# A change to a kernel

A Trainium2 kernel in raw Bass. Each change is traced through the code before it is run; then its result is given, and at the end why.

## The kernel

This version passes the check below. Parts that the changes do not touch are left out, as marked.

~~~python
from contextlib import ExitStack
import concourse.bass as bass
from concourse import mybir
F32 = mybir.dt.float32
BF16 = mybir.dt.bfloat16
F16 = mybir.dt.float16
F32R = mybir.dt.float32r
I32 = mybir.dt.int32
ACT = mybir.ActivationFunctionType
ALU = mybir.AluOpType
AX = mybir.AxisListType
ds = bass.ds
P = 128
D = 64
B, S = 64, 256
TOKENS = B * S
TILES = TOKENS // P
TPB = S // P
BIG = 1e30
def bc(ap, axis, n):
    shape = list(ap.shape)
    shape.insert(axis, n)
    return ap.unsqueeze(axis).broadcast_to(shape)
# ... lines 24 to 26 left out
def chain(eng, sem, i=0, per=0, base=0):
    n = [0]
    def link(ins):
        n[0] += 1
        ins.then_inc(sem, 1)
        eng.wait_ge(sem, base + i * per + n[0])
    link.count = n
    return link
class Stage:
    def __init__(self, nc, name):
        self.nc, self.name = nc, name
# ... lines 38 to 41 left out
    def sb(self, name, shape, dt=F32):
        return self.ctx.enter_context(self.nc.sbuf_tensor(f"{self.name}_{name}", shape, dt))
    def ps(self, name, shape, dt=F32):
        return self.ctx.enter_context(self.nc.psum_tensor(f"{self.name}_{name}", shape, dt))
    def sem(self, name):
        s = self.nc.alloc_semaphore(f"{self.name}_{name}")
        self.sems.append(s)
        return s
# ... lines 50 to 57 left out
        made = st.sem("made")
# ... lines 59 to 90 left out
        scale = st.sb("scale", [D, 1])
# ... lines 92 to 96 left out
        parts = st.sb("parts", [P, NG, 3, D], BF16)
        lane_in = st.sb("lane_in", [P, 2])
        sel = st.sb("sel", [6, NG, P], BF16)
        spread = st.sb("spread", [P, 2, NG, 512], BF16)
        hot = st.sb("hot", [P, 2, NG, 512], BF16)
        bias = st.sb("bias", [P, D])
# ... lines 103 to 105 left out
        cleared, loaded, own = st.sem("cleared"), st.sem("loaded"), st.sem("vec_own")
        ids_in, ids_cast = st.sem("ids_in"), st.sem("ids_cast")
        sel_ready = st.sem("sel_ready")
        pe_prep, prep_read = st.sem("pe_prep"), st.sem("prep_read")
        abs_sum, weff = st.sem("abs_sum"), st.sem("weff")
        spread_full, spread_moved, hot_full, z_full, z_read, parts_ready = (
            st.sem(n) for n in ("spread_full", "spread_moved", "hot_full", "z_full", "z_read", "parts_ready"))
# ... lines 113 to 116 left out
            def _(sp):
                sp.dma_start(w[:], W).then_inc(loaded, 16)
                sp.dma_start(bias[:], b.partition_broadcast(P)).then_inc(loaded, 16)
                sp.wait_ge(cleared, 1)
                for n, grp in enumerate(groups):
                    for m, k in enumerate(grp):
                        sp.dma_start(eg[64 * m:64 * m + V[k], n, EMB * k:EMB * (k + 1)], tables[k]).then_inc(loaded, 16)
# ... lines 124 to 253 left out
        mean, var, std, rstd, gap = (st.sb(n, [P, TILES]) for n in ("mean", "var", "std", "rstd", "gap"))
# ... lines 255 to 258 left out
        params, own = st.sem("params"), st.sem("vec_own")
        var_ready, std_ready = st.sem("var_ready"), st.sem("std_ready")
        normed, turned, evacuated, kept = (st.sem(n) for n in ("normed", "turned", "evacuated", "kept"))
# ... lines 262 to 266 left out
                def _(sp):
                    for c in range(2 * NI):
                        sp.wait_ge(evacuated, 4 + 2 * (c + 1))
                        s = slice(c * HT * P, (c + 1) * HT * P)
                        sp.dma_start(g.XT[D:P, s], g.XT[0:D, s]).then_inc(doubled_in, 16)
                    sp.wait_ge(doubled_in, 16 * 2 * NI)
# ... lines 273 to 371 left out
    ones = doubled or constant
# ... lines 373 to 376 left out
        mean, var, std, rstd, shift, gap = (st.sb(n, [P, TILES]) for n in ("mean", "var", "std", "rstd", "shift", "gap"))
# ... lines 378 to 380 left out
        params, own, ones_made, pool_own = (st.sem(n) for n in ("params", "vec_own", "ones_made", "pool_own"))
        var_ready, std_ready, scaled = st.sem("var_ready"), st.sem("std_ready"), st.sem("scaled")
# ... lines 383 to 562 left out
    rev = st.sb("rev", [n, E])
    v1, v2, r, w1, w2 = (st.sb(x, [n, N]) for x in ("v1", "v2", "r", "w1", "w2"))
    made = st.sem("rev_made")
# ... lines 566 to 593 left out
def route(nc, g, name, Wr, br, E, ahead, probs=False):
    with Stage(nc, name) as st:
        lg, gt = st.sb("L", [P, TILES, E]), st.sb("G", [P, TILES, E])
        L, G = lg[:], gt[:]
        w = st.sb("w", [P, E])
        bias = st.sb("bias", [P, E])
# ... lines 600 to 603 left out
        loaded, own, part_full = st.sem("loaded"), st.sem("vec_own"), st.sem("part_full")
        if probs:
            rsum, mx = st.sb("rsum", [P, TILES]), st.sb("mx", [P, TILES])
            shifted, exped = st.sem("shifted"), st.sem("exped")
        hot, tmp = g.X[:, :, 0:E], g.X[:, :, E:2 * E]
        gates = GateSplit(nc, g, st, E, tmp)
# ... lines 610 to 612 left out
            def _(sp):
                sp.dma_start(w[0:D, :], Wr).then_inc(loaded, 16)
                sp.dma_start(w[D:P, :], Wr).then_inc(loaded, 16)
                sp.dma_start(bias[:], br.partition_broadcast(P)).then_inc(loaded, 16)
                ahead.sync(sp)
# ... lines 618 to 650 left out
            def _(pool):
                parts["pool"](pool)
                gates.gpsimd()
                ahead.gpsimd(pool)
            @block.scalar
            def _(act):
                if probs:
                    act.wait_ge(shifted, 1)
                    nc.scalar.activation(L, L, ACT.Exp).then_inc(exped, 1)
                else:
                    parts["act"](act)
                gates.scalar(act)
class GateSplit:
    def __init__(self, nc, g, st, E, scratch):
        self.nc, self.g, self.E = nc, g, E
        self.g3 = g.GT[:, TOKENS // 2:].rearrange("p (t c) -> p t c", c=D)
        self.rest = scratch
        self.pt = [st.ps(f"gt{k}", [P, 8 * P], BF16) for k in range(2)]
        self.split, self.turned, self.moved, self.zeroed = (
            st.sem(n) for n in ("gates_split", "gates_turned", "gates_moved", "gates_zeroed"))
    def gpsimd(self):
        self.nc.gpsimd.memset(self.g.GT[:, TOKENS // 2:].bitcast(F32), 0.0).then_inc(self.zeroed, 1)
    def vector(self, eng, link, G):
        v, E = self.nc.vector, self.E
# ... lines 675 to 690 left out
    def scalar(self, act):
        for c in range(TILES // 16):
            act.wait_ge(self.turned, c + 1)
            self.nc.scalar.copy(self.g.GT[:, c * 8 * P:(c + 1) * 8 * P], self.pt[c % 2][:]).then_inc(self.moved, 1)
def ratio_steps(nc, v, link, st, L, G, E, hot, tmp):
    N = L.shape[1]
    rev = st.sb("rev", [P, E])
    best, r, total = (st.sb(x, [P, N]) for x in ("best", "r", "total"))
    made = st.sem("rev_made")
    v.wait_ge(made, 1)
    for turn in range(2):
# ... lines 702 to 720 left out
class ExpertTables:
    def __init__(self, nc, st, W1, W2, b1=None, b2=None, Wg=None):
        E, _, F = W1.shape
        self.nc, self.E, self.F, self.gated = nc, E, F, Wg is not None
# ... lines 725 to 727 left out
        self.w2 = st.sb("w2", [F, E, D])
        self.b1s, self.b2f = (None, None) if self.gated else (st.sb("b1", [F, E]), st.sb("b2f", [P, D]))
        self.pick = st.sb("pick", [P, E, P], BF16)
        self.loaded, self.cleared, self.picked = st.sem("loaded"), st.sem("cleared"), st.sem("picked")
        self.LOADS = 5 if self.gated else 10
    def sync(self, sp):
        W1, W2, b1, b2, Wg = self.sources
        E, halves, loaded = self.E, (slice(0, D), slice(D, P)), self.loaded
        for half in halves:
# ... lines 737 to 754 left out
        done = 0
        for base in (0, D):
# ... lines 757 to 761 left out
def experts(nc, g, name, tables, target=None, hide=0, measure=False):
    E, F, gated = tables.E, tables.F, tables.gated
    U = 512
    NB = TOKENS // (2 * U)
    NU = NB * E
    SLOTS = 1 if gated else 2
    w1, wg, w2, b1s, b2f, pick, LOADS = (tables.w1, tables.wg, tables.w2, tables.b1s, tables.b2f, tables.pick, tables.LOADS)
    loaded, picked = tables.loaded, tables.picked
    halves = [slice(0, D), slice(D, P)]
    with Stage(nc, name) as st:
# ... lines 772 to 775 left out
        hid = st.sb("hid", [F, 2, 2, U])
        yT = st.sb("yT", [P, U])
        hp = [st.ps(f"hp{s}", [F, 2, U]) for s in range(SLOTS)]
        h2 = st.ps("h2", [F, 2, U]) if gated else None
        gp = st.ps("gp", [F, 2, U])
        yp = st.ps("yp", [P, U])
        yt = st.ps("yt", [P, U])
        own = st.sem("vec_own")
        hp_full, h2_full, gp_full, act_done, product_ready, hid_full, hid_used = (
            st.sem(n) for n in ("hp_full", "h2_full", "gp_full", "act_done", "product_ready", "hid_full", "hid_used"))
        y_moved, y_turned, y_added, b2_ready = (st.sem(n) for n in ("y_moved", "y_turned", "y_added", "b2_ready"))
        with nc.Block() as block:
            @block.sync
            def _(sp):
                for _ in range(hide):
                    g.order.sync(sp)
            @block.tensor
            def _(pe):
# ... lines 794 to 797 left out
                def hidden(u, w, bank):
                    i, e = divmod(u, E)
                    for odd, half in enumerate(halves):
                        m = nc.tensor.matmul(bank[:, odd, :], w[half, e, :], g.XT[half, i * U:(i + 1) * U], start=True, stop=True)
                    return m
# ... lines 803 to 831 left out
                def turn_back(i):
# ... lines 833 to 856 left out
            def _(act):
                act.wait_ge(loaded, 16 * LOADS)
                def move_y(i):
                    act.wait_ge(hid_used, (i + 1) * E)
                    if i:
                        act.wait_ge(y_turned, i)
                    nc.scalar.copy(yT[:], yp[:]).then_inc(y_moved, 1)
                for u in range(NU):
                    i, e = divmod(u, E)
                    act.wait_ge(hp_full, u + 1)
                    if u >= 2:
                        act.wait_ge(hid_full, u - 1)
                    if gated:
                        nc.scalar.activation(act_out[:, u % 2], hp[u % SLOTS][:], ACT.Silu).then_inc(act_done, 1)
                    else:
                        nc.scalar.activation(act_out[:, u % 2], hp[u % SLOTS][:], ACT.Gelu, bias=b1s[:, e:e + 1]).then_inc(act_done, 1)
# ... lines 873 to 876 left out
            def _(v):
                link = chain(v, own)
                v.wait_ge(loaded, 16 * LOADS)
                if not gated:
                    nc.vector.tensor_copy(b2s[0][:], b2f[:]).then_inc(b2_ready, 1)
                    v.wait_ge(b2_ready, 1)
                    link(nc.vector.tensor_tensor(rest[:], b2f[:], b2s[0][:], ALU.subtract))
                    nc.vector.tensor_copy(b2s[1][:], rest[:]).then_inc(b2_ready, 1)
                    v.wait_ge(b2_ready, 2)
                    link(nc.vector.tensor_tensor(rest[:], rest[:], b2s[1][:], ALU.subtract))
                    nc.vector.tensor_copy(b2s[2][:], rest[:]).then_inc(b2_ready, 1)
                def add(i):
                    v.wait_ge(y_turned, i + 1)
                    h = target[:, 8 * i:8 * i + 8, :].rearrange("p t d -> p (t d)")
                    nc.vector.tensor_tensor(h, h, yt[:], ALU.add).then_inc(y_added, 1)
                def moments(i):
                    v.wait_ge(y_added, i + 1)
# ... lines 894 to 896 left out
                for u in range(NU):
# ... lines 898 to 906 left out
                    nc.vector.tensor_tensor(hid[:, u % 2], act_out[:, u % 2], gp[:], ALU.mult).then_inc(hid_full, 1)
# ... lines 908 to 917 left out
def allocate(nc, ctx):
    g = Shared()
    def sb(name, shape, dt=F32):
        return ctx.enter_context(nc.sbuf_tensor(name, shape, dt))
    g.H = sb("H", [P, TILES, D])
    g.X = sb("X", [P, TILES, D])
    g.part_room = nc.alloc_sbuf_tensor_at("part_room", [P, TOKENS // 4], F32R, offset=nc.sbuf_base - TOKENS * D * 4 // P)
    g.XT = sb("XT", [P, TOKENS])
    g.GT = sb("GT", [P, TOKENS], BF16)
    g.hot_room = nc.alloc_sbuf_tensor_at("hot_room", [P, 4 * 1024], F32R, offset=nc.sbuf_base - 2 * TOKENS + 12 * 1024)
    g.ident, g.ones = sb("ident", [P, P]), sb("ones", [P, P])
    g.identb = sb("identb", [P, P], BF16)
    g.stats = sb("stats", [P, TILES, 6])
    g.eps, g.lane = sb("eps", [P, 1]), sb("lane", [P, 1])
    return g
def store(nc, g, out):
    with Stage(nc, "store") as st:
        stored = st.sem("stored")
        o = out.rearrange("b (j p) d -> p (b j) d", p=P)
        with nc.Block() as block:
            @block.sync
            def _(sp):
                for q in range(4):
# ... lines 941 to 947 stand in the diff
    with Stage(nc, "attx") as kept:
        xs = kept.sb("xs", [P, TILES, W])
        layernorm(nc, g, "ln_a0", g.H, keep=xs[:, :, 0:D], transposed=True, packed=True,
                  room=g.X[:, 0:TILES // 4, :].rearrange("p (k t) d -> p k t d", k=2))
        with Stage(nc, "atta") as st:
            wq, wk = st.sb("wq", [D, 2, D]), st.sb("wk", [D, D])
            M = st.sb("M", [P, 2, D])
            tT = st.sb("tT", [P, 2, S])
            prob, probT = (g.X[:].rearrange("p t d -> p (t d)")[:, n * 2 * TPB * S:(n + 1) * 2 * TPB * S].rearrange(
                "p (k a s) -> p k a s", k=2, a=TPB) for n in range(2))
            mx, nm = st.sb("mx", [P, 2, TPB]), st.sb("nm", [P, 2, TPB])
            rr = st.sb("rr", [P, 2, TPB])
            s_p = [st.ps(f"s_p{k}", [P, TPB, 512]) for k in range(2)]
            t_p = st.ps("t_p", [P, TPB, 512])
            pt, op = st.ps("pt", [P, TPB, S]), st.ps("op", [P, 512])
# ... lines 963 to 966 left out
            sums = op[:, 0:TPB * W].rearrange("p (a c) -> p a c", c=W)
            def score_region(b):
                return s_p[b % 2][:, :, 0:S].rearrange("p a (q k) -> p a q k", q=TPB)
            with nc.Block() as block:
                @block.sync
                def _(sp):
# ... lines 973 to 978 stand in the diff
                def _(pool):
                    nc.gpsimd.memset(xs[:, :, D:W], 1.0).then_inc(ones_set, 1)
                @block.tensor
                def _(pe):
                    pe.wait_ge(loaded, 48)
                    nc.tensor.matmul(op[:, 0:D], wq[:].rearrange("e n d -> e (n d)"), wk[:], start=True, stop=True).then_inc(M_made, 1)
                    pe.wait_ge(M_ready, 2)
                    pe.wait_ge(ones_set, 1)
                    def half_x(b, a):
                        return g.XT[halves[a], b * P:(b + 1) * P]
# ... lines 989 to 1004 left out
                    def turn(b):
# ... lines 1006 to 1085 left out
def attn2(nc, g, q, I):
    turned_norm(nc, g, "ln_ac", g.H, doubled=True)
    HEADS = 8
    HP = HEADS // 2
    NB = 4
    scale = float((D / HEADS) ** -0.5)
    halves = [slice(0, D), slice(D, P)]
    with Stage(nc, "attc") as st:
# ... lines 1094 to 1106 left out
        mx, nm, rs, lnv, r = (st.sb(n, [P, 2, 2, HP, TPB]) for n in ("mx", "nm", "rs", "lnv", "r"))
# ... lines 1108 to 1112 left out
        op, small = st.ps("op", [P, 512]), st.ps("small", [P, 512])
# ... lines 1114 to 1343 left out
                def add(b):
                    v.wait_ge(o_turned, b + 1)
                    h = g.H[:, b * TPB:(b + 1) * TPB, :].rearrange("p a d -> p (a d)")
                    vec.tensor_tensor(h, h, ott, ALU.add).then_inc(h_added, 1)
# ... lines 1348 to 1375 left out
def attn1(nc, g, I):
    turned_norm(nc, g, "ln_attb", g.H, constant=True)
    HEADS, DH, NEIGHBOURS = 8, 8, 31
    SETS, GROUPS, ROWS = 2, 4, 32
    NB = 4
    AHEAD = 2
    ONES = 2 * DH
    scale = float(DH ** -0.5)
    halves = [slice(0, D), slice(D, P)]
    lanes = [slice(ROWS * c, ROWS * c + ROWS) for c in range(GROUPS)]
    with Stage(nc, "attb") as st:
        w, first_row, bias = st.sb("w", [P, 3 * D]), st.sb("first_row", [P, 3 * D]), st.sb("bias", [P, 3 * D])
# ... lines 1388 to 1396 left out
        mx = st.sb("mx", [P, 2, 2, SETS, GROUPS])
        rows = st.sb("rows", [2 * HEADS, 2, P])
        total, o = st.sb("total", [P, 2, P]), st.sb("o", [P, 2, 2, P])
        oT = st.sb("oT", [P, 2, S])
        r1, r2 = st.ps("r1", [P, GROUPS, 512]), st.ps("r2", [P, GROUPS, 512])
        scores_p = r1[:].rearrange("p c (u s k) -> p c u s k", u=2, s=SETS)
        turned_p = r2[:].rearrange("p c (u s k) -> p c u s k", u=2, s=SETS)
# ... lines 1404 to 1601 left out
                def add(b):
                    if b % 8 == 0:
                        v.wait_ge(biased, b // 8 + 1)
                    h = g.H[:, b * TPB:(b + 1) * TPB, :].rearrange("p a d -> p (a d)")
                    return vec.tensor_tensor(h, h, add_p, ALU.add)
# ... lines 1607 to 1623 left out
def attn3(nc, g, I):
    turned_norm(nc, g, "ln_attd", g.H, known=True)
    HEADS, DH = 8, 8
    SETS, GROUPS, ROWS = 2, 4, 32
    NB = 4
    halves = [slice(0, D), slice(D, P)]
    lanes = [slice(ROWS * c, ROWS * c + ROWS) for c in range(GROUPS)]
    with Stage(nc, "attd") as st:
        w = st.sb("w", [P, 3 * D])
        both = st.sb("both", [P, 3 * D])
# ... lines 1634 to 1648 left out
        r1, r2 = st.ps("r1", [P, GROUPS, 512]), st.ps("r2", [P, GROUPS, 512])
# ... lines 1650 to 1659 left out
        LOADS = 16 * 4 + 16 * HEADS
        with nc.Block() as block:
# ... lines 1662 to 1673 left out
            def _(pool):
# ... lines 1675 to 1680 left out
                nc.gpsimd.affine_select(out=decay[:], in_=decay[:], compare_op=ALU.is_ge, fill=0.0, base=0,
                                        pattern=[[0, GROUPS], [0, SETS], [1, P]], channel_multiplier=-1).then_inc(decay_ready, 1)
# ... lines 1683 to 1755 left out
            def _(act):
# ... lines 1757 to 1770 left out
                m.then_inc(exped, 1)
                nc.scalar.activation(kdec[:], tmp8[:], ACT.Exp).then_inc(exped, 1)
                for s in range(SETS):
                    m = nc.scalar.activation(qdec[:, s, :], pos[:], ACT.Exp, scale=nslope_p[:, s:s + 1])
                m.then_inc(exped, 1)
# ... lines 1776 to 1781 left out
            def _(v):
# ... lines 1783 to 1794 left out
                vec.tensor_copy(both[halves[1], 2 * D:3 * D], w[halves[1], 2 * D:3 * D]).then_inc(ready, 1)
                vec.tensor_scalar(nslope[:], nslope[:], -1.0, None, ALU.mult).then_inc(tabs, 1)
                v.wait_ge(made, 3)
# ... lines 1798 to 1803 left out
                vec.reduce_sum(nslope_p[:], mine[:], AX.X).then_inc(tabs, 1)
                v.wait_ge(exped, 3)
# ... lines 1806 to 1820 left out
                def add(b):
                    if b % 8 == 0:
                        v.wait_ge(biased, b // 8 + 1)
                    h = g.H[:, b * TPB:(b + 1) * TPB, :].rearrange("p a d -> p (a d)")
                    return vec.tensor_tensor(h, h, add_p, ALU.add)
# ... lines 1826 to 1830 left out
                def decay_queries(b):
                    v.wait_ge(qk_moved, b + 1)
                    vec.tensor_tensor(qd[:, b % NB], q[:, b % NB, :, P:S], qdec[:], ALU.mult).then_inc(qd_ready, 1)
                for i in range(-1, B + 2):
# ... lines 1835 to 1839 left out
                    if 0 <= i < B:
                        m = move_state(i)
                    if 0 <= i - 2 < B:
                        m = add(i - 2)
                    m.then_inc(misc_read, 1)
                    if i + 1 < B:
                        decay_queries(i + 1)
# ... lines 1847 to 1933 stand in the diff
ROW = EDGES // P
KEY_BASE = 0x20000000
NODE_BITS = 14
LOW = TOKENS - 1
SAMPLES = 32
HIDDEN = {'atta': 64, 'expa': 128, 'attb': 64, 'expb': 125}
class EdgeOrder:
    def __init__(self, nc, g, q, st):
        self.nc, self.g, self.q = nc, g, q
        rooms = [g.XT[:, TOKENS // 2 + n * ROW:TOKENS // 2 + (n + 1) * ROW] for n in range(3)]
        self.bufs, self.other = rooms[0:2], rooms[2]
        self.plus, self.minus, self.turn = st.sb("plus", [P, 8]), st.sb("minus", [P, 8]), st.sb("turn", [P, 6])
        self.lane_i, self.bits = st.sb("lane_i", [P, 1], I32), st.sb("bits", [P, 1], I32)
        self.node, self.lane, self.block, self.start = (st.sb(n, [P, TILES]) for n in ("node", "lane", "block", "start"))
        self.index = st.sb("index", [P, TILES], I32)
        self.stepped, self.loaded, self.signs_own = st.sem("stepped"), st.sem("edges_in"), st.sem("signs_own")
        self.swapped = [st.sem(f"swapped{h}") for h in range(2)]
        self.gathered = [st.sem(f"gathered{k}") for k in range(2)]
# ... lines 1952 to 1975 left out
        self.at = {"vector": 0, "sync": 0}
# ... lines 1977 to 1986 left out
    def load(self, sp, edges):
        rows = edges.rearrange("two (p f) -> two p f", p=P)
        sp.dma_start(self.bufs[0].bitcast(I32), rows[0]).then_inc(self.loaded, 16)
        sp.dma_start(self.other.bitcast(I32), rows[1]).then_inc(self.loaded, 16)
    def signs(self, v):
        vec = self.nc.vector
        link = chain(v, self.signs_own)
# ... lines 1994 to 2002 left out
        vec, n = self.nc.vector, self.at["vector"]
# ... lines 2004 to 2062 left out
    def search(self, pool):
        gp, g = self.nc.gpsimd, self.g
        C = 16
        chunks = TILES // C
        done = [0]
# ... lines 2068 to 2074 left out
        def look(table, width, turn, counts):
            rooms = [x[:, 0:C * width].rearrange("p (c w) -> p c w", w=width) for x in places]
            def fetch(n):
                for c in range(n * C, (n + 1) * C):
                    gp.indirect_dma_start(out=rooms[n % 2][:, c - n * C, :], out_offset=None, in_=table,
                                          in_offset=bass.IndirectOffsetOnAxis(ap=self.index[:, c:c + 1], axis=0)
# ... lines 2081 to 2109 left out
TAB = CH + HEADS2
ST = 2 * HEADS2 + CH
class Gat:
    def __init__(self, nc, g, ctx):
        def sb(name, shape, dt=F32):
            return ctx.enter_context(nc.sbuf_tensor("gat_" + name, shape, dt))
# ... lines 2116 to 2132 left out
        self.table = ctx.enter_context(nc.sbuf_tensor("gat_table", [P, TILES, TAB], F32))
# ... lines 2134 to 2142 left out
        parts = st.sb("parts", [P, 2])
        count, hot, tri = st.sb("count", [P, P]), st.sb("hot", [P, 2, P]), st.sb("tri", [P, P])
        iota = st.sb("iota", [P, P])
        tot, ones = st.sb("tot", [P, TILES]), st.sb("ones", [P, TILES])
        count_p, sums_p = st.ps("count_p", [P, P]), st.ps("sums_p", [P, 2, TILES])
        made, own, floats, sampled, hot_ready, counted, copied, summed = (
            st.sem(n) for n in ("made", "vec_own", "floats", "sampled", "hot_ready", "counted", "copied", "summed"))
# ... lines 2150 to 2152 left out
            def _(pool):
                nc.gpsimd.iota(iota[:], pattern=[[1, P]], base=0, channel_multiplier=0,
                               allow_small_or_imprecise_dtypes=True).then_inc(made, 1)
                nc.gpsimd.memset(tri[:], 1.0).then_inc(made, 1)
                pool.wait_ge(made, 2)
                nc.gpsimd.affine_select(out=tri[:], in_=tri[:], compare_op=ALU.is_gt, fill=0.0, base=0,
                                        pattern=[[1, P]], channel_multiplier=-1).then_inc(made, 1)
            @block.sync
            def _(sp):
                sp.dma_start(q.t_keys, keys).then_inc(order.stored, 16)
                sp.wait_ge(floats, 1)
                sp.dma_start(q.t_blocks.rearrange("(p n) w -> p (n w)", p=P), spare).then_inc(order.stored, 16)
                sp.wait_ge(sampled, 1)
                sp.dma_start(q.t_samples, samples[:]).then_inc(order.stored, 16)
            @block.tensor
            def _(pe):
                pe.wait_ge(hot_ready, 2)
                nc.tensor.matmul(count_p[:], hot[:, 0, :], hot[:, 1, :], start=True, stop=True).then_inc(counted, 1)
                pe.wait_ge(copied, 1)
                pe.wait_ge(made, 3)
                nc.tensor.matmul(sums_p[:, 0, :], g.ones[:], count[:], start=True, stop=True)
                nc.tensor.matmul(sums_p[:, 1, :], tri[:], count[:], start=True, stop=True).then_inc(summed, 1)
# ... lines 2175 to 2206 left out
        own, shift_ready, shifted, ends_ready, ends_out = (
            st.sem(n) for n in ("vec_own", "shift_ready", "shifted", "ends_ready", "ends_out"))
# ... lines 2209 to 2211 left out
            def _(sp):
                sp.wait_ge(ends_ready, 1)
                with nc.allow_non_contiguous_dma(reason="two columns, turned"):
                    sp.dma_start(q.t_edge_dst.rearrange("two p -> p two"), ends[:]).then_inc(ends_out, 16)
                sp.wait_ge(ends_out, 16)
            @block.tensor
            def _(pe):
                pe.wait_ge(shift_ready, 1)
                nc.tensor.matmul(next_p[:], shift[:], start[:], start=True, stop=False)
                nc.tensor.matmul(next_p[:], wrap[:], later[:], start=False, stop=True).then_inc(shifted, 1)
# ... lines 2222 to 2254 left out
GROUPS, PER_GROUP = 7, 4
# ... lines 2256 to 2258 left out
BLOCKS = 4
# ... lines 2260 to 2271 left out
        self.table = q.t_place
# ... lines 2273 to 2275 left out
    def vector(self, v):
        vec = self.nc.vector
        whole = self.whole.bitcast(I32)
        vec.tensor_scalar(whole.rearrange("p (n c) -> p n c", c=ON_PE), self.src, LOW_BITS, None,
                          ALU.logical_shift_right).then_inc(self.split, 1)
        v.wait_ge(self.split, 1)
        vec.tensor_copy(self.place, whole).then_inc(self.placed, 1)
    def tensor(self, pe):
        pe.wait_ge(self.placed, 1)
        for n, (at, width) in enumerate(self.blocks):
            m = self.nc.tensor.transpose(self.pt[0:width, n * P:(n + 1) * P], self.place[:, at:at + width], self.g.ident[:])
        m.then_inc(self.places_turned, 1)
    def scalar(self, act):
        act.wait_ge(self.places_turned, 1)
        full, (_, width) = len(self.blocks) - 1, self.blocks[-1]
        for a, b, rows in ((0, 512, P), (512, full * P, P), (full * P, (full + 1) * P, width)):
            if b > a:
                m = self.nc.scalar.copy(self.turned[0:rows, a:b], self.pt[0:rows, a:b])
        m.then_inc(self.places_moved, 1)
    def sync(self, sp):
        full, (at, width) = len(self.blocks) - 1, self.blocks[-1]
        sp.wait_ge(self.places_moved, 1)
        sp.dma_start(self.table[0:at, :].rearrange("(b c) e -> c b e", c=P),
                     self.turned[:, 0:full * P].rearrange("p (b e) -> p b e", e=P)).then_inc(self.places_out, 16)
        sp.dma_start(self.table[at:at + width, :], self.turned[0:width, full * P:]).then_inc(self.places_out, 16)
# ... lines 2301 to 2340 left out
            def _(pe):
                pe.wait_ge(loaded, 64)
                for t in range(TILES):
                    half, c = slice(D * (t % 2), D * (t % 2) + D), t // 2
                    m = nc.tensor.matmul(hp[:, t % 2, c, :], g.XT[half, c * P:(c + 1) * P], w[half, :], start=True, stop=True)
                m.then_inc(full, 1)
                places.tensor(pe)
            @block.scalar
            def _(act):
                places.scalar(act)
# ... lines 2351 to 2389 left out
    def __init__(self, st, parts, C, decay=None, reset=None):
        self.C = C
        self.diff = st.sb("diff", [parts, 2, C, HEADS2])
        self.reset = st.sb("reset", [parts, C]) if reset is None else reset
        self.decay = st.sb("decay", [parts, C, HEADS2]) if decay is None else decay
        self.addend = st.sb("addend", [parts, C, HEADS2 + CH])
# ... lines 2396 to 2760 left out
            def _(act):
                act.wait_ge(diff_ready, 1)
                nc.scalar.activation(soft.diff[:], soft.diff[:], ACT.Exp).then_inc(exped, 1)
                act.wait_ge(diff_ready, 2)
                nc.scalar.activation(weight[:], weight[:], ACT.Exp).then_inc(weighed, 1)
# ... lines 2766 to 2801 left out
def node_gates(nc, g, q, b_gat, gamma, beta, ahead):
    E = 4
    GROUPS = 4
    GT = TILES // GROUPS
    with Stage(nc, "gates") as st:
# ... lines 2807 to 2813 left out
        mean = st.sb("mean", [P, TILES])
        L, G = (st.sb(n, [P, TILES, E]) for n in ("L", "G"))
        hot, tmp = (g.XT[:, at:at + TILES * E].rearrange("p (t e) -> p t e", e=E) for at in (TOKENS // 2, TOKENS // 2 + TILES * E))
        own, loaded, diff_ready, exped, var_ready, std_ready = (
            st.sem(n) for n in ("vec_own", "loaded", "diff_ready", "exped", "var_ready", "std_ready"))
        gathered = [st.sem(f"gathered{n}") for n in range(GROUPS)]
        gates = GateSplit(nc, g, st, E, tmp[:])
        with nc.Block() as block:
            parts = {}
            @block.sync
            def _(sp):
                for n, t in enumerate((b_gat, gamma, beta)):
                    sp.dma_start(params[:, n, :], t.partition_broadcast(P)).then_inc(loaded, 16)
                ahead.sync(sp)
            @block.vector
            def _(v):
# ... lines 2830 to 2834 left out
                for n in range(GROUPS):
                    s = slice(n * GT, (n + 1) * GT)
                    v.wait_ge(gathered[n], 16 * GT)
                    link(vec.tensor_tensor(m[:, s], run[:, s, 0:HEADS2], own_e[:, s], ALU.max))
                    vec.tensor_tensor(diff[:, n, 0], run[:, s, 0:HEADS2], m[:, s], ALU.subtract)
                    vec.tensor_tensor(diff[:, n, 1], own_e[:, s], m[:, s], ALU.subtract).then_inc(diff_ready, 1)
                    v.wait_ge(exped, n + 1)
# ... lines 2842 to 2857 left out
                    done = vec.reduce_sum(mean[:, s], part[:, s], AX.X)
                    link(done) if n + 1 < GROUPS else done.then_inc(var_ready, 1)
# ... lines 2860 to 2870 left out
            def _(act):
                for n in range(GROUPS):
                    act.wait_ge(diff_ready, n + 1)
                    nc.scalar.activation(diff[:, n], diff[:, n], ACT.Exp).then_inc(exped, 1)
                act.wait_ge(var_ready, 1)
                nc.scalar.activation(mean[:], mean[:], ACT.Sqrt, bias=g.eps[:], scale=1.0 / CH).then_inc(std_ready, 1)
# ... lines 2877 to 2879 left out
            def _(pool):
                for t in range(TILES):
                    nc.gpsimd.indirect_dma_start(
                        out=run[:, t, :], out_offset=None, in_=q.t_state,
                        in_offset=bass.IndirectOffsetOnAxis(ap=q.end_row[:, t:t + 1], axis=0)).then_inc(gathered[t // GT], 16)
# ... lines 2885 to 2888 left out
            def _(pe):
                gates.tensor(pe)
def ffn2(nc, g, q, I):
    turned_norm(nc, g, "ln_f2", g.H, known=True)
    with Stage(nc, "expc_in") as kept:
        tables = ExpertTables(nc, kept, I["L2_ffn_W1"], I["L2_ffn_W2"], I["L2_ffn_b1"], I["L2_ffn_b2"])
        with ExitStack() as ctx:
            q.tables(nc, ctx)
# ... lines 2897 to 2899 left out
            node_gates(nc, g, q, I["L2_ffn_b_gat"], I["L2_ffn_ln_gamma"], I["L2_ffn_ln_beta"], ahead=tables)
        experts(nc, g, "expc", tables, target=g.H, measure=True)
def forward(nc, g, I, out):
    ids = [I[k] for k in ("x", "itok_BS_0_255", "itok_BS_0_511", "itok_BS_0_127", "itok_BS_0_63", "itok_BS_0_3")]
    tables = [I["L0_tok_E_" + k] for k in ("et", "fc", "sc", "of", "tt", "rc")]
    with ExitStack() as ctx:
        q = Gat(nc, g, ctx)
        with Stage(nc, "order") as st:
            g.order = EdgeOrder(nc, g, q, st)
# ... lines 2909 to 2922 stand in the diff
    attn3(nc, g, I)
    turned_norm(nc, g, "ln_f3", g.H, known=True)
    with Stage(nc, "expd_in") as kept:
        tables_d = ExpertTables(nc, kept, I["L3_ffn_w1"], I["L3_ffn_w3"], Wg=I["L3_ffn_w2"])
        route(nc, g, "routd", I["L3_ffn_gate_w"], I["L3_ffn_gate_b"], 16, probs=True, ahead=tables_d)
        experts(nc, g, "expd", tables_d, target=g.H)
# ... lines 2929 to 2957 left out
~~~

## The check

Each version is built for the chip and then run in the instruction-level simulator with its race detector on. The run must end, and the outputs must be finite and agree with the reference within bounds. A version can fail by a data race, a semaphore race, a deadlock, NaN or inf, wrong values, a read of memory that it has not written, or a refusal by the build. The simulator fills memory that was never written with NaN and refuses most reads of bytes that still belong to an earlier tile.

## Change 1, to the kernel above

~~~diff
--- before.py
+++ after.py
@@ -941,7 +941,7 @@
                     t = slice(q * TILES // 4, (q + 1) * TILES // 4)
                     sp.dma_start(o[:, t, :], g.H[:, t, :]).then_inc(stored, 16)
                 sp.wait_ge(stored, 64)
-def attn0(nc, g, I):
+def attn0(nc, g, I, pairs):
     scale = D ** -0.5
     halves = [slice(0, D), slice(D, P)]
     W = D + 1
@@ -973,6 +973,7 @@
                     for n in range(2):
                         sp.dma_start(wq[:, n, :], I["L0_attn_Wq"]).then_inc(loaded, 16)
                     sp.dma_start(wk[:], I["L0_attn_Wk"]).then_inc(loaded, 16)
+                    pairs.sync(sp)
                     for _ in range(HIDDEN["atta"]):
                         g.order.sync(sp)
                 @block.gpsimd
@@ -1847,87 +1848,224 @@
                     if 0 <= i - 3:
                         moments(i - 3)
                 link(moments(B - 1))
-def route_sequences(nc, g, name, Wr, br, E, ahead):
+PAIR = 2 * (2 * D + D)
+class PairTable:
+    def __init__(self, nc, st, W1, W2):
+        self.E = E = W1.shape[0]
+        self.W1, self.W2 = W1, W2
+        self.table = nc.dram_tensor("expert_pairs", [E * E * P, PAIR], F32).ap()
+        self.built = st.sem("pairs_built")
+        self.BUILDS = 6 * E
+    def sync(self, sp):
+        E = self.E
+        rows = self.table.rearrange("(a c p) (s f) -> a c p s f", a=E, c=E, s=2)
+        for e in range(E):
+            for half in range(2):
+                d = slice(half * D, half * D + D)
+                source = bc(self.W1[e], 1, E)
+                sp.dma_start(rows[e, :, d, 0, 0:P].rearrange("c d f -> d c f"), source).then_inc(self.built, 16)
+                sp.dma_start(rows[:, e, d, 1, 0:P].rearrange("a d f -> d a f"), source).then_inc(self.built, 16)
+            source = bc(self.W2[e], 1, E)
+            sp.dma_start(rows[e, :, :, 0, P:P + D].rearrange("c p f -> p c f"), source).then_inc(self.built, 16)
+            sp.dma_start(rows[:, e, :, 1, P:P + D].rearrange("a p f -> p a f"), source).then_inc(self.built, 16)
+def sequence_experts(nc, g, name, pairs, Wr, br, b1, b2, target, hide):
+    E = pairs.E
+    NB, NH = 6, 3
+    SLOT_RATE = -(-hide // B)
     capacity = float(-(-TOKENS * 5 // (4 * E)))
+    halves = [slice(0, D), slice(D, P)]
     with Stage(nc, name) as st:
         w, bias = st.sb("w", [P, E]), st.sb("bias", [B, E])
+        b1s, b2s = st.sb("b1", [E, P]), st.sb("b2", [E, 2, D])
+        rev = st.sb("rev", [B, E])
         mean = st.sb("mean", [P, B])
-        rw, load, hot, tmp, gt = (st.sb(n, [B, 1, E]) for n in ("rw", "load", "hot", "tmp", "gt"))
-        mx, rs = st.sb("mx", [B, 1]), st.sb("rs", [B, 1])
-        diag = st.sb("diag", [B, B, E])
-        G = st.sb("G", [P, TILES, E])
-        rest = st.sb("rest", [P, TILES, E])
-        small = st.ps("small", [P, 2, E])
-        spread = st.ps("spread", [P, B, E])
-        loaded, own = st.sem("loaded"), st.sem("vec_own")
-        mean_ready, product, probs_ready, diag_ready = (st.sem(n) for n in ("mean_ready", "product", "probs_ready", "diag_ready"))
-        shifted, exped = st.sem("shifted"), st.sem("exped")
-        gates = GateSplit(nc, g, st, E, rest[:])
+        rw, load, tmp = (st.sb(n, [B, 1, E]) for n in ("rw", "load", "tmp"))
+        hots = st.sb("hots", [B, 3, E])
+        mx, rs, best1, best2, r1, r2, w2e = (st.sb(n, [B, 1]) for n in ("mx", "rs", "best1", "best2", "r1", "r2", "w2e"))
+        vals, diag = st.sb("vals", [B, 3]), st.sb("diag", [B, 3, B])
+        idx = st.sb("idx", [P, B], I32)
+        hotT, sel = st.sb("hotT", [E, 3, B]), st.sb("sel", [P, 3, B])
+        chosen = st.sb("chosen", [P, NB, PAIR])
+        hid = st.sb("hid", [P, NH, 2, S])
+        yT = st.sb("yT", [P, 2, P])
+        spread, misc = st.ps("spread", [P, 3, B]), st.ps("misc", [P, 512])
+        small = misc[:, 0:2 * E].rearrange("p (n e) -> p n e", n=2)
+        turned_p = misc[0:E, 128:128 + 3 * B].rearrange("e (n b) -> e n b", n=3)
+        sel_p = misc[:, 320:320 + 3 * B]
+        hp = [st.ps(f"hp{n}", [P, 2, S]) for n in range(2)]
+        yp, yt = ([st.ps(f"{m}{n}", [P, 512]) for n in range(2)] for m in ("yp", "yt"))
+        names = ("loaded", "made", "own", "mean_ready", "product", "probs_ready", "shifted", "exped", "gap_ready", "gap_exped",
+                 "vals_ready", "spread_full", "hots_turned", "idx_ready", "hotT_ready", "sel_full", "sel_ready",
+                 "scaled", "hp_full", "hid_full", "used", "y_moved", "y_turned", "y_added")
+        (loaded, made, own, mean_ready, product, probs_ready, shifted, exped, gap_ready, gap_exped,
+         vals_ready, spread_full, hots_turned, idx_ready, hotT_ready, sel_full, sel_ready,
+         scaled, hp_full, hid_full, used, y_moved, y_turned, y_added) = (st.sem(n) for n in names)
+        gathered = [st.sem(f"gathered{n}") for n in range(NB)]
         with nc.Block() as block:
-            parts = {}
             @block.sync
             def _(sp):
-                sp.dma_start(w[0:D, :], Wr).then_inc(loaded, 16)
-                sp.dma_start(w[D:P, :], Wr).then_inc(loaded, 16)
+                for half in halves:
+                    sp.dma_start(w[half, :], Wr).then_inc(loaded, 16)
                 sp.dma_start(bias[:], br.partition_broadcast(B)).then_inc(loaded, 16)
-                ahead.sync(sp)
+                sp.dma_start(b1s[:], b1).then_inc(loaded, 16)
+                for n in range(2):
+                    sp.dma_start(b2s[:, n, :], b2).then_inc(loaded, 16)
+                for _ in range(hide):
+                    g.order.sync(sp)
+            @block.gpsimd
+            def _(pool):
+                nc.gpsimd.iota(rev[:], pattern=[[-1, E]], base=E, channel_multiplier=0,
+                               allow_small_or_imprecise_dtypes=True).then_inc(made, 1)
+                pool.wait_ge(pairs.built, 16 * pairs.BUILDS)
+                pool.wait_ge(idx_ready, 1)
+                for b in range(B):
+                    if b >= NB:
+                        pool.wait_ge(used, b - NB + 1)
+                    nc.gpsimd.indirect_dma_start(
+                        out=chosen[:, b % NB, :], out_offset=None, in_=pairs.table,
+                        in_offset=bass.IndirectOffsetOnAxis(ap=idx[:, b:b + 1], axis=0)).then_inc(gathered[b % NB], 16)
             @block.tensor
             def _(pe):
-                pe.wait_ge(loaded, 48)
+                pe.wait_ge(loaded, 96)
                 pe.wait_ge(mean_ready, 1)
                 nc.tensor.matmul(small[0:B, 0, :], mean[:], w[:], start=True, stop=True).then_inc(product, 1)
                 pe.wait_ge(probs_ready, 1)
                 nc.tensor.matmul(small[0:B, 1, :], g.ones[0:B, 0:B], rw[:, 0, :], start=True, stop=True).then_inc(product, 1)
-                pe.wait_ge(diag_ready, 1)
-                nc.tensor.matmul(spread[:], g.ones[0:B, :], diag[:], start=True, stop=True).then_inc(product, 1)
-                gates.tensor(pe)
-            @block.vector
-            def _(v):
-                link = chain(v, own)
-                def softmax(turn):
-                    link(nc.vector.tensor_reduce(mx[:], rw[:], AX.XY, ALU.max))
-                    nc.vector.tensor_scalar(rw[:], rw[:], mx[:], None, ALU.subtract).then_inc(shifted, 1)
-                    v.wait_ge(exped, turn)
-                    link(nc.vector.tensor_reduce(rs[:], rw[:], AX.XY, ALU.add))
-                    link(nc.vector.reciprocal(rs[:], rs[:]))
-                link(nc.vector.reduce_sum(mean[:], g.XT[:, 0:TOKENS // 2].rearrange("d (b q) -> d b q", q=P), AX.X))
-                nc.vector.tensor_scalar(mean[:], mean[:], 1.0 / S, None, ALU.mult).then_inc(mean_ready, 1)
-                v.wait_ge(loaded, 48)
-                v.wait_ge(product, 1)
-                link(nc.vector.tensor_tensor(rw[:, 0, :], small[0:B, 0, :], bias[:], ALU.add))
-                softmax(1)
-                nc.vector.tensor_scalar(rw[:], rw[:], rs[:], None, ALU.mult).then_inc(probs_ready, 1)
-                v.wait_ge(product, 2)
-                link(nc.vector.tensor_scalar(load[:, 0, :], small[0:B, 1, :], float(S), None, ALU.mult))
-                link(nc.vector.reciprocal(load[:], load[:]))
-                link(nc.vector.tensor_scalar(load[:], load[:], capacity, 1.0, ALU.mult, ALU.min))
-                link(nc.vector.tensor_tensor(rw[:], rw[:], load[:], ALU.mult))
-                softmax(2)
-                link(nc.vector.tensor_scalar(rw[:], rw[:], rs[:], None, ALU.mult))
-                vec, parts["pool"], parts["act"] = top2_steps(nc, v, link, st, rw[:], gt[:], E, hot[:], tmp[:])
-                vec()
-                nc.vector.tensor_tensor(diag[:], bc(g.ident[0:B, 0:B], 2, E), bc(gt[:, 0, :], 1, B), ALU.mult).then_inc(diag_ready, 1)
-                v.wait_ge(product, 3)
-                link(nc.vector.tensor_copy(G[:].rearrange("p (b a) e -> p b a e", a=TPB), bc(spread[:], 2, TPB)))
-                gates.vector(v, link, G[:])
-            @block.gpsimd
-            def _(pool):
-                parts["pool"](pool)
-                gates.gpsimd()
-                ahead.gpsimd(pool)
+                pe.wait_ge(vals_ready, 1)
+                nc.tensor.matmul(spread[:], g.ones[0:B, :], diag[:], start=True, stop=True).then_inc(spread_full, 1)
+                for n in range(3):
+                    m = nc.tensor.transpose(turned_p[:, n, :], hots[:, n, :], g.ident[0:B, 0:B])
+                m.then_inc(hots_turned, 1)
+                pe.wait_ge(hotT_ready, 1)
+                nc.tensor.matmul(sel_p[:, 0:2 * B], b1s[:], hotT[:, 0:2, :], start=True, stop=True)
+                nc.tensor.matmul(sel_p[:, 2 * B:], b2s[:].rearrange("e n d -> e (n d)"), hotT[:, 2, :],
+                                 start=True, stop=True).then_inc(sel_full, 1)
+                def hidden(b):
+                    pe.wait_ge(gathered[b % NB], 16 * (b // NB + 1))
+                    if b >= 2:
+                        pe.wait_ge(hid_full, b - 1)
+                    for e in range(2):
+                        for a, half in enumerate(halves):
+                            m = nc.tensor.matmul(hp[b % 2][:, e, a * P:(a + 1) * P], chosen[half, b % NB, e * 3 * D:e * 3 * D + P],
+                                                 g.XT[half, b * P:(b + 1) * P], start=True, stop=True)
+                    m.then_inc(hp_full, 1)
+                def out(b):
+                    pe.wait_ge(hid_full, b + 1)
+                    pe.wait_ge(scaled, b + 1)
+                    if b >= 2:
+                        pe.wait_ge(y_moved, b - 1)
+                    for e in range(2):
+                        for a, half in enumerate(halves):
+                            m = nc.tensor.matmul(yp[b % 2][half, 0:P], chosen[:, b % NB, e * 3 * D + P:(e + 1) * 3 * D],
+                                                 hid[:, b % NH, e, a * P:(a + 1) * P], start=e == 0, stop=e == 1)
+                    m.then_inc(used, 1)
+                def turn_back(b):
+                    pe.wait_ge(y_moved, b + 1)
+                    if b >= 2:
+                        pe.wait_ge(y_added, b - 1)
+                    nc.tensor.transpose(yt[b % 2][:, 0:P], yT[:, b % 2, :], g.ident[:]).then_inc(y_turned, 1)
+                for i in range(B + 3):
+                    if i < B:
+                        hidden(i)
+                    if 0 <= i - 2 < B:
+                        out(i - 2)
+                    if 0 <= i - 3:
+                        turn_back(i - 3)
             @block.scalar
             def _(act):
                 for turn in range(2):
                     act.wait_ge(shifted, turn + 1)
                     nc.scalar.activation(rw[:], rw[:], ACT.Exp).then_inc(exped, 1)
-                parts["act"](act)
-                gates.scalar(act)
-def ffn1(nc, g, q, I):
+                act.wait_ge(gap_ready, 1)
+                nc.scalar.activation(w2e[:], best2[:], ACT.Exp).then_inc(gap_exped, 1)
+                act.wait_ge(sel_ready, 1)
+                def hide_units(b):
+                    act.wait_ge(hp_full, b + 1)
+                    if b >= NH:
+                        act.wait_ge(used, b - NH + 1)
+                    for e in range(2):
+                        m = nc.scalar.activation(hid[:, b % NH, e, :], hp[b % 2][:, e, :], ACT.Gelu, bias=sel[:, e, b:b + 1])
+                    m.then_inc(hid_full, 1)
+                def move_y(b):
+                    act.wait_ge(used, b + 1)
+                    if b >= 2:
+                        act.wait_ge(y_turned, b - 1)
+                    nc.scalar.activation(yT[:, b % 2, :], yp[b % 2][:, 0:P], ACT.Identity, bias=sel[:, 2, b:b + 1]).then_inc(y_moved, 1)
+                for i in range(B + 2):
+                    if i < B:
+                        hide_units(i)
+                    if 0 <= i - 2:
+                        move_y(i - 2)
+            @block.vector
+            def _(v):
+                vec = nc.vector
+                link = chain(v, own)
+                def softmax(turn):
+                    link(vec.tensor_reduce(mx[:], rw[:], AX.XY, ALU.max))
+                    vec.tensor_scalar(rw[:], rw[:], mx[:], None, ALU.subtract).then_inc(shifted, 1)
+                    v.wait_ge(exped, turn)
+                    link(vec.tensor_reduce(rs[:], rw[:], AX.XY, ALU.add))
+                    link(vec.reciprocal(rs[:], rs[:]))
+                link(vec.reduce_sum(mean[:], g.XT[:, 0:TOKENS // 2].rearrange("d (b q) -> d b q", q=P), AX.X))
+                vec.tensor_scalar(mean[:], mean[:], 1.0 / S, None, ALU.mult).then_inc(mean_ready, 1)
+                v.wait_ge(loaded, 96)
+                v.wait_ge(product, 1)
+                link(vec.tensor_tensor(rw[:, 0, :], small[0:B, 0, :], bias[:], ALU.add))
+                softmax(1)
+                vec.tensor_scalar(rw[:], rw[:], rs[:], None, ALU.mult).then_inc(probs_ready, 1)
+                v.wait_ge(product, 2)
+                link(vec.tensor_scalar(load[:, 0, :], small[0:B, 1, :], float(S), None, ALU.mult))
+                link(vec.reciprocal(load[:], load[:]))
+                link(vec.tensor_scalar(load[:], load[:], capacity, 1.0, ALU.mult, ALU.min))
+                link(vec.tensor_tensor(rw[:], rw[:], load[:], ALU.mult))
+                softmax(2)
+                link(vec.tensor_scalar(rw[:], rw[:], rs[:], None, ALU.mult))
+                v.wait_ge(made, 1)
+                for n, (best, r) in enumerate(((best1, r1), (best2, r2))):
+                    link(vec.tensor_reduce(best[:], rw[:], AX.XY, ALU.max))
+                    link(vec.tensor_scalar(tmp[:], rw[:], best[:], None, ALU.is_equal))
+                    link(vec.tensor_tensor(tmp[:, 0, :], tmp[:, 0, :], rev[:], ALU.mult))
+                    link(vec.tensor_reduce(r[:], tmp[:], AX.XY, ALU.max))
+                    link(vec.tensor_scalar(hots[:, n, :], rev[:], r[:], None, ALU.is_equal))
+                    if n == 0:
+                        link(vec.scalar_tensor_tensor(rw[:, 0, :], hots[:, 0, :], -3e38, rw[:, 0, :], ALU.mult, ALU.add))
+                vec.tensor_tensor(best2[:], best2[:], best1[:], ALU.subtract).then_inc(gap_ready, 1)
+                link(vec.tensor_scalar(vals[:, 0:1], r1[:], -float(E), float(E * E + E), ALU.mult, ALU.add))
+                link(vec.tensor_tensor(vals[:, 0:1], vals[:, 0:1], r2[:], ALU.subtract))
+                v.wait_ge(gap_exped, 1)
+                link(vec.tensor_scalar(vals[:, 1:2], w2e[:], 1.0, None, ALU.add))
+                link(vec.reciprocal(vals[:, 1:2], vals[:, 1:2]))
+                link(vec.tensor_tensor(vals[:, 2:3], w2e[:], vals[:, 1:2], ALU.mult))
+                link(vec.tensor_scalar(hots[:, 2, :], hots[:, 0, :], vals[:, 1:2], None, ALU.mult))
+                link(vec.scalar_tensor_tensor(hots[:, 2, :], hots[:, 1, :], vals[:, 2:3], hots[:, 2, :], ALU.mult, ALU.add))
+                vec.tensor_tensor(diag[:], bc(g.ident[0:B, 0:B], 1, 3), bc(vals[:], 2, B), ALU.mult).then_inc(vals_ready, 1)
+                v.wait_ge(spread_full, 1)
+                vec.tensor_scalar(idx[:], spread[:, 0, :], float(P), g.lane[:], ALU.mult, ALU.add).then_inc(idx_ready, 1)
+                v.wait_ge(hots_turned, 1)
+                vec.tensor_copy(hotT[:], turned_p).then_inc(hotT_ready, 1)
+                v.wait_ge(sel_full, 1)
+                vec.tensor_copy(sel[:].rearrange("p n b -> p (n b)"), sel_p).then_inc(sel_ready, 1)
+                def scale(b):
+                    v.wait_ge(gathered[b % NB], 16 * (b // NB + 1))
+                    w2 = chosen[:, b % NB, :].rearrange("p (s f) -> p s f", s=2)[:, :, P:]
+                    vec.tensor_tensor(w2, w2, bc(spread[:, 1:3, b], 2, D), ALU.mult).then_inc(scaled, 1)
+                def add(b):
+                    v.wait_ge(y_turned, b + 1)
+                    x = target[:, TPB * b:TPB * b + TPB, :].rearrange("p a d -> p (a d)")
+                    vec.tensor_tensor(x, x, yt[b % 2][:, 0:P], ALU.add).then_inc(y_added, 1)
+                done = 0
+                for i in range(B + 3):
+                    if i < B:
+                        scale(i)
+                    while done < hide and done < (i + 1) * SLOT_RATE:
+                        g.order.vector(v)
+                        done += 1
+                    if 0 <= i - 3:
+                        add(i - 3)
+                v.wait_ge(y_added, B)
+def ffn1(nc, g, q, pairs, I):
     turned_norm(nc, g, "ln_f1", g.H, keep=g.X)
-    with Stage(nc, "expb_in") as kept:
-        tables = ExpertTables(nc, kept, I["L1_ffn_W1"], I["L1_ffn_W2"], I["L1_ffn_b1"], I["L1_ffn_b2"])
-        route_sequences(nc, g, "routb", I["L1_ffn_Wr"], I["L1_ffn_br"], 8, ahead=tables)
-        experts(nc, g, "expb", tables, target=g.X, hide=HIDDEN["expb"])
+    sequence_experts(nc, g, "expb", pairs, I["L1_ffn_Wr"], I["L1_ffn_br"], I["L1_ffn_b1"], I["L1_ffn_b2"], g.X, HIDDEN["expb"])
     lane_of_nodes(nc, g, q, g.order)
     layernorm(nc, g, "ln_out1", g.X, I["L1_ffn_gamma"], I["L1_ffn_beta"], add=g.H, drained=(g.order.stored, 48))
 EDGES = 262144
@@ -2909,14 +3047,15 @@
             constants(nc, g)
             embed(nc, g, ids, tables, I["L0_tok_W"], I["L0_tok_b"])
             layernorm(nc, g, "ln_tok", g.H, I["L0_tok_gamma"], I["L0_tok_beta"], keep=g.H, edges=I["L2_ffn_edge_index"])
-            attn0(nc, g, I)
+            pairs = PairTable(nc, st, I["L1_ffn_W1"], I["L1_ffn_W2"])
+            attn0(nc, g, I, pairs)
             turned_norm(nc, g, "ln_in0", g.H, again=(I["L0_ffn_gamma"], I["L0_ffn_beta"]))
             with Stage(nc, "expa_in") as kept:
                 tables_a = ExpertTables(nc, kept, I["L0_ffn_W1"], I["L0_ffn_W2"], I["L0_ffn_b1"], I["L0_ffn_b2"])
                 route(nc, g, "routa", I["L0_ffn_Wr"], I["L0_ffn_br"], 8, ahead=tables_a)
                 experts(nc, g, "expa", tables_a, target=g.H, hide=HIDDEN["expa"])
             attn1(nc, g, I)
-            ffn1(nc, g, q, I)
+            ffn1(nc, g, q, pairs, I)
             attn2(nc, g, q, I)
             locate_runs(nc, g, q, g.order)
         ffn2(nc, g, q, I)
~~~

### Trace

1. Hunks in order.
   - `attn0` gains `pairs`, and its sync block calls `pairs.sync(sp)` before the `g.order.sync` steps.
   - `PairTable` is new: DRAM `expert_pairs` [8*8*128, 384] and semaphore `pairs_built`.
   - `route_sequences` and the `experts` call of `ffn1` give way to `sequence_experts`. Its PSUM is `spread`, `misc`, `hp0/1`, `yp0/1` and `yt0/1`. Its SBUF rings are `chosen` (6), `hid` (3) and `yT` (2). It has six `gathered` semaphores and 24 others.
   - `ffn1` and `forward` pass `pairs` along.

2. Is the pair table fully written? A row is PAIR = 2*(128+64) = 384 floats, viewed as s=2, f=192. For each e, the W1 loop writes `rows[e, :, d, 0, 0:P]` and `rows[:, e, d, 1, 0:P]` for two halves, four DMAs. W2 adds two more into `P:P + D`. That makes 6 per e and 48 in all, and BUILDS = 48. Slots s=0 and s=1 are disjoint, and every a, c and p is covered. This takes F=128; the input shapes are not printed. The gather follows `pool.wait_ge(pairs.built, 16 * pairs.BUILDS)`, the full 768, so no partial count can release it.

3. Loads: w twice, bias, b1, b2 twice, which is 6*16 = 96. Both PE and vector wait for 96. `mean` reads `g.XT[:, 0:TOKENS // 2]`, the packed layout that the removed code also read.

4. Is the pair index right? `rev` holds 8-j, so r1 = 8-e1 and r2 = 8-e2. Then -8*r1 + 72 - r2 = 8*e1 + e2, the row order of (a c). Multiplying by 128 and adding `g.lane` gives the table row. After the first winner, -3e38 masks it. The weights 1/(1+x) and x/(1+x), with x = exp(best2-best1), are the softmax of the two values. Every dependent vector step has a `link` or a wait on another engine's signal, such as `gap_exped`.

5. `misc` bank: `small` takes columns 0..15, `turned_p` 128..319, `sel_p` 320..511. Could PE write there while vector reads? The transposes follow `vals_ready`, which comes after the `small` reads. The `sel_p` matmuls follow `hotT_ready`, and the vector copy follows `sel_full`. A later start flag clears bits and leaves data, so the finished results stay. These accesses are ordered.

6. Are eight banks enough? `spread` uses 768 B and the other seven 2 KiB each, one bank apiece if bank-aligned: exactly eight. SBUF rings take 9216 + 6144 + 1024 B, and the larger tables of the old path are gone.

7. The gather ring.
   - b=0 to 5 start freely. b=6 waits `used` 1, the end of `out(0)`, which itself waited `scaled` 1.
   - `hidden(6)` waits `gathered[0]` 32, and so does `scale(6)`.
   - b=63 uses slot 3 and count 176. The next DMA on a semaphore is issued only after the former one was consumed, so counts do not mix.
   - Does `scale` race with `hidden` in one slot? `scale` writes columns 128..191 and 320..383, while `hidden` reads 0..127 and 192..319. They are disjoint.

8. Can the pipelines lock?
   - At i=3, PE runs hidden(3) (needs hid_full 2), out(1) (hid_full 2, scaled 2), then turn_back(0) (y_moved 1).
   - ScalarE reaches move_y(0) after hide_units(2), whose hidden(2) was already issued.
   - hide_units(3) needs used 1, given by out(0) at i=2.
   - In the middle, at i=30, out(28) needs y_moved 27, given by move_y(26); this follows hide_units(28), and hidden(28) is already issued.
   - At the end, out(63) is at i=65 and turn_back(63) at i=66. Vector add(63) is at i=66.
   - Order steps: ceil(125/64) = 2 per trip and 134 possible, so all 125 run, matching the 125 on sync. No cycle appears; the inner waits of the order steps are left out.

9. Operands of the output path. `out` writes `yp[b % 2][half, 0:P]` with K=128, so the halves are column tiles on different quadrants. Flags e==0 and e==1 open and close a group per half, and the start of half 1 clears only quadrants 2 and 3. The bias `sel[:, 2, b]` carries the weighted b2 on both halves. `turn_back` gives token rows with (a d) columns, which fits tiles 2b and 2b+1. `scale` takes a single PSUM input, `spread[:, 1:3, b]`.

10. Now `hidden`. `hp = [st.ps(f"hp{n}", [P, 2, S]) ...]` is 2*256*4 = 2048 B, one bank. For each e, a=0 multiplies `chosen[half...]` and `g.XT[half...]` from partitions 0..63, and a=1 from 64..127. Both write `hp[b % 2][:, e, a*P:(a+1)*P]`, all four quadrants. So for b=0 the four matmuls alternate row tiles 0, 64, 0, 64 into one bank with no wait between them.

11. Does issue order save it? The Trainium skill's PSUM page says different row tiles may not access one bank at the same time and that software must synchronise them. It measured PSUM_COLLISION for such pairs at four or more fp32 columns; here there are 128. Queue order gives ordered starts and ends, but the tensor page shows matmuls on different row groups overlapping, starting about 4 ns apart. Disjoint columns do not help, since the collision is per bank and quadrant.

12. How does the unchanged code place such pairs? `experts` has `[F, 2, U]` with U=512, so `bank[:, odd, :]` is a separate bank per half. `attn0` pads `s_p` and `t_p` to `[P, TPB, 512]` though only `0:S` of `s_p` is used. `attn1` has `r1` as `[P, GROUPS, 512]` with lanes of 32 rows. Those layouts give each row tile its own bank; the new `hp` does not.

13. Weighing. The table, index, ring, weights and pipeline counts close. What stays open is the pair of row tiles writing one `hp` bank, present in every trip from b=0 and cured by no line. Whether the checker treats two matmuls of one queue as conflicting is the uncertainty. The forecast is a PSUM bank conflict in `hidden(0)`, with a clean pass as the alternative.

Verdict before the run: it fails with a data race (chance of passing: 42 in 100).

### Result

The version failed with a data race.

~~~text
PsumBankConflict: PSUM bank conflict (core 0): PE WRITE(expb_hp0) and the earlier PE WRITE(expb_hp0) both use PSUM bank 2, partitions 0-31, and nothing orders them: the earlier instruction is PE instruction #7476 and engine PE is only synchronized with PE instructions through #7473. PSUM collision: two Tensor Engine matmuls from different row tiles (stationary operands at SBUF partitions 0 and 64, tiling mode 64x128) write the same PSUM bank quadrant (partitions 0-127 and 0-127) without ordering. The PE array runs different row tiles of one tiling mode concurrently; on trn2 this is NRT error 1004 (PSUM_COLLISION) at 4 or more fp32 columns per matmul and silently wrong sums at 1-2 columns.
Prior Instruction I-17071 :  PE Matmult wait:S[expb_gathered0]>=16 out=[dt.float32@expb_hp0_set:[[512, 128], [1, 128]]] in=[dt.float32@XT_set:[[16384, 64], [1, 128]], dt.float32@expb_chosen_set:[[2304, 64], [1, 128]]] start_tensor_calc=True stop_tensor_calc=True tile_size=(64, 128) tile_position=(0, 0) 
Current Instruction I-17072 :  PE Matmult out=[dt.float32@expb_hp0_set+128:[[512, 128], [1, 128]]] in=[dt.float32@XT_set+1048576:[[16384, 64], [1, 128]], dt.float32@expb_chosen_set+147456:[[2304, 64], [1, 128]]] start_tensor_calc=True stop_tensor_calc=True tile_size=(64, 128) tile_position=(64, 0) 
~~~

## Trying a fix

Steps 10 to 12 found it: instructions I-17071 and I-17072 are the `a` = 0 and 1 matmuls of `hidden(0)`, row tiles 0 and 64, both writing `expb_hp0` in bank 2. Here each row tile can be given its own bank; indexing the two banks by `a` keeps the total.

~~~diff
--- before.py
+++ after.py
@@ -1893,5 +1893,5 @@
         turned_p = misc[0:E, 128:128 + 3 * B].rearrange("e (n b) -> e n b", n=3)
         sel_p = misc[:, 320:320 + 3 * B]
-        hp = [st.ps(f"hp{n}", [P, 2, S]) for n in range(2)]
+        hp = st.ps("hp", [P, 2, 512])
         yp, yt = ([st.ps(f"{m}{n}", [P, 512]) for n in range(2)] for m in ("yp", "yt"))
         names = ("loaded", "made", "own", "mean_ready", "product", "probs_ready", "shifted", "exped", "gap_ready", "gap_exped",
@@ -1943,9 +1943,9 @@
                 def hidden(b):
                     pe.wait_ge(gathered[b % NB], 16 * (b // NB + 1))
-                    if b >= 2:
-                        pe.wait_ge(hid_full, b - 1)
+                    if b >= 1:
+                        pe.wait_ge(hid_full, b)
                     for e in range(2):
                         for a, half in enumerate(halves):
-                            m = nc.tensor.matmul(hp[b % 2][:, e, a * P:(a + 1) * P], chosen[half, b % NB, e * 3 * D:e * 3 * D + P],
+                            m = nc.tensor.matmul(hp[:, a, e * P:(e + 1) * P], chosen[half, b % NB, e * 3 * D:e * 3 * D + P],
                                                  g.XT[half, b * P:(b + 1) * P], start=True, stop=True)
                     m.then_inc(hp_full, 1)
@@ -1985,5 +1985,6 @@
                         act.wait_ge(used, b - NH + 1)
                     for e in range(2):
-                        m = nc.scalar.activation(hid[:, b % NH, e, :], hp[b % 2][:, e, :], ACT.Gelu, bias=sel[:, e, b:b + 1])
+                        m = nc.scalar.activation(hid[:, b % NH, e, :].rearrange("p (a q) -> p a q", a=2), hp[:, :, e * P:(e + 1) * P],
+                                                 ACT.Gelu, bias=sel[:, e, b:b + 1])
                     m.then_inc(hid_full, 1)
                 def move_y(b):
~~~

Row tile 0 now writes only the first bank of `hp` and row tile 64 only the second. PSUM stays at eight banks. `hidden(b)` waits for `hid_full` b, given by `hide_units(b - 1)`, which needs `hidden(b - 1)` and `out(b - 4)`, both issued earlier, so no cycle appears. One activation reads both banks through a strided pattern. The remaining risk is a later fault, in the output path or the order steps, that this stop hid. Chance of passing: 84 in 100.

The patched version passed the check.

The pass confirms that one bank per row tile, with the stricter `hid_full` wait, ends the conflict, and the check finds no later fault; the patched version was not run on a chip. The patch cures the fault. It gives up the two `hp` buffers: `hidden(b)` can no longer overlap the activations of b - 1. That wait is needed with one pair of banks; with the other PSUM tensors left as they are, a second pair would need two more than the eight.

## Why change 1 failed

The deciding rule stands in the message and in the Trainium skill's PSUM page: different row tiles of one tiling mode may not write one bank quadrant at the same time, and software must order them. Before the change `ffn1` called `experts`, whose `[F, 2, U]` tensors with U = 512 give `bank[:, odd, :]` a bank per half.

A chip would be harmed: the skill page measured error 1004 at four or more fp32 columns, and here there are 128. This kernel on a chip: not run.

The trace in hindsight. Steps 10 and 11 decided it, and step 12's contrast with the padded layouts supports it. Recounted: 6*8 = 48 builds, 6*16 = 96 loads, the ring of b=63 at slot 3 with count 16*11 = 176, and 2*67 = 134 order steps possible for 125.

The result settles the doubt in step 13: the checker does count two matmuls of one queue as a conflict when they come from different row tiles of one tiling mode and write one bank quadrant with no wait or explicit drain between them. Step 2 rested on unprinted input shapes, step 8 on omitted waits of the order steps, and step 12 on left-out matmuls of `attn0` and `attn1`; only those of `experts` are printed. The patched version keeps the table, index and gather ring, and it passed.

To carry over. When matmuls of one tiling mode run on different row tiles, as here where the operands start at partitions 0 and 64, check that no two from different row tiles write the same 32-partition quadrant of one PSUM bank without a wait or an explicit drain between them; separate columns of one bank and program order on the queue are not enough.
